# A change to a kernel

A Trainium2 kernel in raw Bass. Each change is traced through the code before it is run; then its result is given, and at the end why.

## The inputs

The reference program's inputs, by name, type and shape:

~~~text
x: float32 [6250, 128]
src: int32 [106250]
dst: int32 [106250]
edge_attr_20: float32 [106250, 20]
edge_weight: float32 [106250]
L0_gnn_W: float32 [128, 128]
L0_gnn_b: float32 [128]
L0_gnn_gamma: float32 [128]
L0_gnn_beta: float32 [128]
L1_gnn_W_in2f: float32 [128, 128]
L1_gnn_W_f1: float32 [128, 20]
L1_gnn_b_f1: float32 [128]
L1_gnn_W_f2: float32 [128, 128]
L1_gnn_b_f2: float32 [128]
L1_gnn_W_o1: float32 [128, 128]
L1_gnn_b_o1: float32 [128]
L1_gnn_W_o2: float32 [128, 128]
L1_gnn_b_o2: float32 [128]
L2_gnn_theta_w: float32 [4, 128, 128]
L2_gnn_theta_b: float32 [4, 128]
L2_gnn_phi_w: float32 [4, 128, 128]
L2_gnn_phi_b: float32 [4, 128]
L3_gnn_W1: float32 [128, 128]
L3_gnn_b1: float32 [128]
L3_gnn_W2: float32 [128, 128]
L3_gnn_b2: float32 [128]
~~~

## The kernel

This version passes the check below. Parts that the changes do not touch are left out, as marked.

~~~python
import concourse.bass as bass
from concourse import mybir
from contextlib import ExitStack
P = 128
N = 6250
E = 106250
F = 128
K_ATTR = 20
NT = -(-N // P)
N_PAD = NT * P
GROUP = 7
SIZES = [6] * 7 + [5, 2]
# ... lines 13 to 16 left out
HALF = 16
T = -(-E // (P * UNROLL)) * UNROLL
# ... lines 19 to 23 left out
BUFS = 4
SPAN = BUFS * HALF
ROUNDS = T // SPAN
QUAD = 4
CQ = HALF // QUAD
ACCS = 4
TB = -(-T // P)
# ... lines 31 to 34 left out
ALPHA = 0.01
SMU_S = 2.0 ** 0.5 * 2.5 * (1 - ALPHA)
SMU_G = (1 - ALPHA) / SMU_S
ROW_SUM = E_PAD
ROW_MAX = E_PAD + 1
LAYERS = 4
KA = QUAD * K_ATTR + 1
NW = 5 + 2 * LAYERS
COLS = 32
OWN = 28
BATCH = (COLS - OWN) * P
LAST = T // COLS - 1
CHUNKS = 7
# ... lines 48 to 53 stand in the diff
assert ONE + N_PAD < 0x7F00 and BATCH % SPREAD == 0
assert sum(SIZES) == NT and max(SIZES) <= GROUP and T % BLOCK == 0 and E < E_PAD
def pieces(n, per):
    return [(t, min(per, n - t)) for t in range(0, n, per)]
def gnn_kernel(nc, x, src, dst, edge_attr, edge_weight, w0, b0, gamma, beta, w_in2f, w_f1, b_f1,
               w_f2, b_f2, w_o1, b_o1, w_o2, b_o2, theta_w, theta_b, phi_w, phi_b, w1, b1, w2, b2, out):
    f32, i32, u32, bf16 = mybir.dt.float32, mybir.dt.int32, mybir.dt.uint32, mybir.dt.bfloat16
    i16 = mybir.dt.int16
    ALU = mybir.AluOpType
    ACT = mybir.ActivationFunctionType
    ds = bass.ds
    ctx = ExitStack()
    with ctx:
        def sb(name, shape, dt=f32):
            return ctx.enter_context(nc.sbuf_tensor(name, shape, dt))
        def dram(name, shape, dt=f32):
            return nc.dram_tensor(name, shape, dt, kind="Internal").ap()
        cleared = []
        def sem(name, phase=True):
            s = ctx.enter_context(nc.semaphore(name))
            if phase:
                cleared.append(s)
            return s
        def wait(eng, s, value):
            if not isinstance(value, int) or value > 0:
                eng.wait_ge(s, value)
        def hold(eng, s, value):
            if not isinstance(value, int) or value > 0:
                eng.wait_ge(s, value)
                if not isinstance(value, int):
                    eng.sem_inc(held[eng.engine], 1)
        table = dram("table", (N_PAD, F))
        run_rows = dram("run_rows", (E_PAD + 2, F))
        fill_rows = dram("fill_rows", (E_PAD + N_PAD, F))
        attr_pad = dram("attr_pad", (E_PAD, K_ATTR))
# ... lines 89 to 94 stand in the diff
        fill_view = fill_rows[0:E_PAD, :].rearrange("(p t) f -> p (t f)", t=T)
        XF = sb("XF", [P, NT * F])
        TF = sb("TF", [P, NT * F])
        X = XF[:, :].rearrange("p (t f) -> p t f", t=NT)
        TBL = TF[:, :].rearrange("p (t f) -> p t f", t=NT)
        BASE = sb("BASE", [P, NT, F])
        HT = BASE[:, :, :].rearrange("p a b -> p (a b)")
        KEEP = sb("KEEP", [P, T])
        RESET = sb("RESET", [P, T])
        WEIGHT = sb("WEIGHT", [P, T])
        SRCF = sb("SRCF", [P, T])
        SCAT = sb("SCAT", [P, T])
        ident = sb("ident", [P, P])
# ... lines 108 to 112 left out
        iota_i = sb("iota_i", [P, P], i32)
        iota_pi = sb("iota_pi", [P, 1], i32)
        Z = sb("Z", [P, NT * F // 2])
        zeros = Z[:, 0:HALF * F]
        neutral = sb("neutral", [2, F])
        no_node = sb("no_node", [1, BLOCK])
        WORK = sb("WORK", [P, 4 * HALF * F])
        RUN = WORK[:, :].rearrange("p (b t f) -> p b t f", b=BUFS, t=HALF)
        FILL = WORK[:, 2 * HALF * F:].rearrange("p (h t f) -> p h t f", h=2, t=HALF)
# ... lines 122 to 125 left out
        SRC, DP, LOI, HII = (field(k, i32) for k in range(4))
# ... lines 127 to 132 left out
        idx_sum = sb("idx_sum", [P, NT], i32)
        idx_max = sb("idx_max", [P, NT], i32)
        idx_first = sb("idx_first", [P, NT], i32)
        seg = sb("seg", [P, 4])
        idx_patch = sb("idx_patch", [P, 1], i32)
        first_dst = sb("first_dst", [P, 1], i32)
# ... lines 139 to 144 left out
        stage = sb("stage", [P, BUFS, HALF], i32)
        G = Z[:, HALF * F:HALF * F + 8 * F].rearrange("p (a f) -> p a f", f=F)
        carry_t = sb("carry_t", [P, 2, P])
        patch = sb("patch", [P, 2, F])
# ... lines 149 to 156 left out
        WT = sb("WT", [P, 2, F])
# ... lines 158 to 162 left out
        WE = sb("WE", [P, LAYERS, 2 * F])
        W12 = sb("W12", [P, 2, F])
        cols = sb("cols", [P, 6])
        rowb = sb("rowb", [1, 4 + 2 * LAYERS, F])
# ... lines 167 to 170 left out
        wf1 = sb("wf1", [P, K_ATTR])
        W1Q = sb("W1Q", [KA, QUAD, F])
        W21Q = sb("W21Q", [KA, QUAD, F])
        pick_one = sb("pick_one", [1, KA])
        AF = sb("AF", [P, 2 * CQ * KA])
        AT = AF[:, :].rearrange("p (h q k) -> p h q k", h=2, q=CQ)
        ATT = sb("ATT", [KA, 4, P])
        GH = FT[:, :, 0:QUAD * P]
        HX = BASE[:, 0:2 * QUAD, :]
        MSG = BASE[:, 2 * QUAD:4 * QUAD, :].rearrange("p (s j) f -> p s j f", s=2)
        SAME = BASE[:, 4 * QUAD:8 * QUAD, :].rearrange("p (s j) f -> p s j f", s=4)
# ... lines 182 to 187 stand in the diff
        KEYS = S[:, 0:NT * SPREAD // 2]
        KEYS_I = S[:, 0:NT * SPREAD // 2].bitcast(i16).rearrange("p (t e) -> p t e", t=NT)
        EKEYS_I = AF[:, 0:BATCH].bitcast(i16).rearrange("p (h e) -> p h e", h=2)
        EKEYS = AF[:, 0:BATCH].bitcast(bf16).rearrange("p (h e) -> p h e", h=2)
        banks = [ctx.enter_context(nc.psum_tensor(f"bank{i}", [P, 1024], f32)) for i in range(4)]
        def gsl(g, first=0, n=None):
            a = STARTS[g] + first
            return slice(a, a + (SIZES[g] if n is None else n))
        def group_rows(ap, g):
            return ap[gsl(g).start * P:gsl(g).stop * P, :].rearrange("(t p) f -> p t f", p=P)
        def bank(i, n=1):
            return banks[i // 2][:, i % 2 * 512:(i % 2 + n) * 512]
# ... lines 200 to 204 left out
        loads_s, loads_a, consts = sem("loads_s"), sem("loads_a"), sem("consts")
        order_v, order_p, order_a = sem("order_v"), sem("order_p"), sem("order_a")
        pe_done, cp_done = sem("pe_done"), sem("cp_done")
        blocks_ready, blocks_out = sem("blocks_ready"), sem("blocks_out")
        hot, counted = sem("hot"), sem("counted")
        ht_scaled, ht_turned = sem("ht_scaled"), sem("ht_turned")
        src_turned, src_sb = sem("src_turned"), sem("src_sb")
        staged, reduced = sem("staged"), sem("reduced")
        stored = [sem(f"stored{i}") for i in range(BUFS)]
        zeroed = [sem(f"zeroed{i}") for i in range(2)]
        rows_in = [sem(f"rows_in{i}") for i in range(2)]
        fill_in = [sem(f"fill_in{i}") for i in range(2)]
        attr_in = [sem(f"attr_in{i}") for i in range(2)]
        acc_in = [sem(f"acc_in{i}") for i in range(2)]
        spread, compared = sem("spread"), sem("compared")
        attr_turned, attr_sb = sem("attr_turned"), sem("attr_sb")
# ... lines 221 to 227 stand in the diff
        turned, turned_sb = sem("turned"), sem("turned_sb")
        projected, table_ready, evicted = sem("projected"), sem("table_ready"), sem("evicted")
        table_out = sem("table_out")
        agg_turned, agg_sb, agg_projected = sem("agg_turned"), sem("agg_sb"), sem("agg_projected")
# ... lines 232 to 237 stand in the diff
        rows_landed = [sem(f"rows_landed{i}", phase=False) for i in range(2)]
        patched = sem("patched", phase=False)
        firsts = sem("firsts", phase=False)
        x_in = sem("x_in", phase=False)
        added = [sem(f"added{k}", phase=False) for k in range(ACCS)]
        class Total:
            gathers = [0] * SLOTS
            rows = [0, 0]
            patches = 0
        total = Total()
        def clear():
            with nc.Block() as block:
                @block.sync
                def _(sp):
# ... lines 252 to 254 left out
                def _(act):
# ... lines 256 to 258 left out
                def _(pe):
                    for s in cleared[2::3]:
                        pe.sem_clear(s)
        class Steps:
            def __init__(self, eng, s):
                self.eng, self.s, self.n = eng, s, 0
# ... lines 265 to 267 left out
            def join(self):
                wait(self.eng, self.s, self.n)
# ... lines 270 to 272 left out
        with nc.Block() as block:
            @block.gpsimd
            def _(pool):
# ... lines 276 to 284 left out
                pool.affine_select(out=ident[:], in_=ones[:], compare_op=ALU.is_equal, fill=0.0,
# ... lines 286 to 291 left out
            def _(dve):
# ... lines 293 to 295 left out
                dve.memset(no_node[:], float(2 * N_PAD))
# ... lines 297 to 301 left out
            def _(sp):
# ... lines 303 to 319 left out
            def _(act):
# ... lines 321 to 334 left out
                for k, b in enumerate([b_f2, b_o2, b1, b2]):
                    load(rowb[:, k, :], b.rearrange("(a n) -> a n", a=1))
                load(rowb[:, 4:4 + LAYERS, :], theta_b.rearrange("(a l) n -> a l n", a=1))
                load(rowb[:, 4 + LAYERS:, :], phi_b.rearrange("(a l) n -> a l n", a=1))
                act.wait_ge(loads_a, n)
        clear()
        with nc.Block() as block:
            @block.tensor
            def _(pe):
                for k in range(NW):
                    wait(pe, cp_done, k - 3)
                    nc.tensor.transpose(bank(k % 4)[:, 0:F], raw[:, k, :], ident[:]).then_inc(pe_done, 1)
                for k in range(3):
                    nc.tensor.matmul(bank(4)[:, k * F:(k + 1) * F], ones[0:1, :], rowb[:, 1 + k, :],
                                     start=True, stop=True)
                for l in range(LAYERS):
                    for k, first in ((4 + l, True), (4 + LAYERS + l, False)):
                        m = nc.tensor.matmul(bank(5)[:, l * F:(l + 1) * F], ones[0:1, :], rowb[:, k, :],
                                             start=first, stop=not first)
# ... lines 354 to 356 left out
                for j in range(QUAD):
                    nc.tensor.transpose(bank(j)[0:KA, 0:F], WB[:, j, :], ident[:])
                    nc.tensor.matmul(bank(4 + j)[0:KA, 0:F] if j > 1 else bank(j)[0:KA, F:2 * F],
                                     WB[:, j, :], WF2L[:], start=True, stop=False)
                    m = nc.tensor.matmul(bank(4 + j)[0:KA, 0:F] if j > 1 else bank(j)[0:KA, F:2 * F],
                                         pick_one[:], rowb[:, 0, :], start=False, stop=True)
                m.then_inc(pe_done, 1)
            @block.scalar
            def _(act):
                for k in range(NW):
                    act.wait_ge(pe_done, k + 1)
                    p = bank(k % 4)[:, 0:F]
                    if k < 2:
                        last = act.copy(WT[:, k, :], p)
                    elif k in (2, 4):
                        g, lin = (WF2G, WF2L) if k == 2 else (WO2G, WO2L)
                        act.activation(g[:], p, ACT.Copy, scale=SMU_G)
                        last = act.activation(lin[:], p, ACT.Copy, scale=ALPHA)
                    elif k == 3:
                        last = act.copy(WO1[:], p)
                    else:
                        which, l = divmod(k - 5, LAYERS)
                        last = act.copy(WE[:, l, 0:F] if which == 0 else BASE[:, l, :], p)
                    last.then_inc(cp_done, 1)
                act.wait_ge(pe_done, NW + 1)
                act.copy(bias_o2[:], bank(4)[:, 0:F])
                act.copy(bias_g[:, :, :].rearrange("p a b -> p (a b)"), bank(4)[:, F:3 * F])
                act.copy(bias_e[:, :, :].rearrange("p a b -> p (a b)"), bank(5))
                act.wait_ge(pe_done, NW + 2)
                for j in range(QUAD):
                    act.copy(W1Q[:, j, :], bank(j)[0:KA, 0:F])
                    act.copy(W21Q[:, j, :], bank(4 + j)[0:KA, 0:F] if j > 1 else bank(j)[0:KA, F:2 * F])
                act.activation(cols[:, 5:6], cols[:, 4:5], ACT.Copy, scale=SMU_S)
            @block.gpsimd
            def _(pool):
# ... lines 392 to 401 left out
            def _(dve):
# ... lines 403 to 406 left out
                st.did(dve.tensor_copy(SRCF[:], SRC[:, 0:T]))
# ... lines 408 to 425 left out
                st.did(dve.tensor_tensor(SRC_HI[:, 0:T], SRCF[:], SRC_LO[:, 0:T], ALU.subtract))
                st.did(dve.tensor_tensor(seg[:, 3:4], seg[:, 3:4], seg[:, 0:1], ALU.add))
                st.did(dve.tensor_single_scalar(SCAT[:], SRCF[:], float(ONE), ALU.add))
# ... lines 429 to 440 left out
        SRC_T = WORK[:, first_free:first_free + TB * P].bitcast(bf16)
        assert first_free + TB * P <= 4 * (T + 8)
        srct = SRC_T[:, 0:2 * TB * P].rearrange("t (k b p) -> t k b p", k=2, b=TB)
        KEY_T = WORK[:, 9 * (T + 8):9 * (T + 8) + TB * P // 2].bitcast(i16)
        assert 9 * (T + 8) + TB * P // 2 <= 4 * HALF * F
        keyt = KEY_T[:, :].rearrange("t (b p) -> t b p", b=TB)
# ... lines 447 to 479 left out
        def turn_features(pe, g, b, source=None):
            for t in range(SIZES[g]):
                m = nc.tensor.transpose(bank(b + t // 4)[:, t % 4 * P:(t % 4 + 1) * P],
                                        FE[:, g % 2, t, :] if source is None else source(t), ident[:])
            return m
        def copy_turned(act, g, b):
            act.wait_ge(turned, g + 1)
            wait(act, projected, g - 1)
            for t, n in pieces(SIZES[g], 4):
                i = act.copy(FT[:, g % 2, t * P:(t + n) * P], bank(b + t // 4)[:, 0:n * P])
            i.then_inc(turned_sb, 1)
        def store_table(sp):
            for g in range(NG):
                sp.wait_ge(table_ready, g + 1)
                sp.dma_start(group_rows(table, g), TBL[:, gsl(g), :]).then_inc(table_out, 16)
# ... lines 495 to 497 left out
        with nc.Block() as block:
            @block.vector
            def _(dve):
                st = Steps(dve, order_v)
                le, tile, upto, last, first, has, root, node = (tmpn[:, k, :] for k in range(8))
# ... lines 503 to 553 left out
                st.then(dve.tensor_copy(first, bank(7)[:, 0:NT]))
                dve.tensor_tensor(deg[:], last_pad[:, 1:NT + 1], first, ALU.subtract).then_inc(cp_done, 1)
# ... lines 556 to 569 left out
                st.then(dve.tensor_single_scalar(last, last_pad[:, 1:NT + 1], -1.0, ALU.add))
                for o, row in ((idx_sum, ROW_SUM), (idx_max, ROW_MAX)):
                    st.then(dve.tensor_single_scalar(le, last, -float(row), ALU.add))
                    st.then(dve.tensor_tensor(le, le, has, ALU.mult))
                    st.then(dve.tensor_single_scalar(le, le, float(row), ALU.add))
                    st.then(dve.tensor_copy(o[:], le))
                st.then(dve.tensor_single_scalar(node, node, float(E_PAD), ALU.add))
                st.then(dve.tensor_tensor(le, first, node, ALU.subtract))
# ... lines 578 to 585 left out
            def _(pe):
# ... lines 587 to 599 left out
                                         start=t == 0, stop=t == BLOCKS - 1)
                m.then_inc(counted, 1)
                pe.wait_ge(cp_done, 1)
                nc.tensor.matmul(bank(7)[:, 0:NT], upper[:], deg[:], start=True, stop=True)
                nc.tensor.matmul(bank(7)[:, 64:64 + NT], ones[:], deg[:], start=True, stop=True)
                nc.tensor.matmul(bank(6)[:, 0:P], cont_cols[:, 0, :], ident[:], start=True, stop=True)
                nc.tensor.matmul(bank(6)[:, P:2 * P], cont_cols[:, 1, :], ident[:], start=True,
                                 stop=True).then_inc(pe_done, 1)
                first_product(0)
                for k in range(3 * TB):
                    which, b = divmod(k, TB)
                    w = min(P, T - b * P)
# ... lines 612 to 617 stand in the diff
                nc.tensor.matmul(bank(7)[:, 0:NT], G[:, 0, :], last_pad[:, 1:NT + 1], start=True, stop=False)
                nc.tensor.matmul(bank(7)[:, 0:NT], G[:, 1, :], last_pad[:, 0:NT], start=False,
                                 stop=True).then_inc(pe_done, 1)
                for g in range(NG):
                    pe.wait_ge(ht_scaled, g + 1)
                    wait(pe, table_ready, g - 1)
                    turn_features(pe, g, 2 + 2 * (g % 2),
                                  lambda t: HT[:, (STARTS[g] + t) * P:(STARTS[g] + t + 1) * P])\
                        .then_inc(ht_turned, 1)
            @block.scalar
            def _(act):
                def first_rows(g):
                    act.wait_ge(projected, g + 1)
                    for t, n in pieces(SIZES[g], 4):
                        i = act.activation(HT[:, (STARTS[g] + t) * P:(STARTS[g] + t + n) * P],
                                           bank(4 + t // 4)[:, 0:n * P], ACT.Identity, bias=cols[:, 0:1])
                    i.then_inc(evicted, 1)
                for g in range(NG):
                    node_norm(act, g)
                    if g > 0:
                        first_rows(g - 1)
                    copy_turned(act, g, 2)
                    if g > 0:
                        continue
                    for k in range(3 * TB):
                        which, b = divmod(k, TB)
# ... lines 644 to 649 stand in the diff
                act.wait_ge(bn_done, 1)
                for g in range(NG):
                    h = HT[:, STARTS[g] * P:(STARTS[g] + SIZES[g]) * P]
                    act.activation(h, h, ACT.Identity, bias=bnp[:, 6:7], scale=bnp[:, 4:5])\
                        .then_inc(ht_scaled, 1)
                act.wait_ge(cp_done, 3)
                act.activation(tmpn[:, 6, :], deg[:], ACT.Sqrt, bias=ones[:, 0:1]).then_inc(order_a, 1)
            @block.gpsimd
            def _(pool):
                pool.wait_ge(blocks_ready, 1)
                pool.wait_ge(blocks_out, 32)
                for k, tiles in enumerate(splits):
# ... lines 662 to 665 left out
                    total.rows[k] += 16 * len(tiles)
            @block.sync
            def _(sp):
                n = 0
                def store(o, i):
                    nonlocal n
                    sp.dma_start(o, i).then_inc(loads_s, 16)
                    n += 16
                sp.dma_start(dst_blocks[0:P * BLOCKS, :].rearrange("(p t) e -> p (t e)", p=P),
                             DSTF[:, 0:T]).then_inc(blocks_out, 16)
                sp.dma_start(dst_blocks[P * BLOCKS:, :], no_node[:]).then_inc(blocks_out, 16)
                store(run_rows[ROW_SUM:ROW_SUM + 1, :], zeros[0:1, 0:F])
                store(run_rows[ROW_MAX:ROW_MAX + 1, :], neutral[0:1, :])
                store(attr_pad.rearrange("e k -> (e k)")[0:E * K_ATTR].rearrange("(a b) -> a b", a=50),
                      edge_attr.rearrange("e k -> (e k)").rearrange("(a b) -> a b", a=50))
                store(attr_pad[E:E + P, :], zeros[:, 0:K_ATTR])
                left = E_PAD - E - P
                if left > 0:
                    store(attr_pad[E + P:E_PAD, :], zeros[0:left, 0:K_ATTR])
                for k in range(ACCS):
                    rows = acc_dram[k].rearrange("(p t) f -> p (t f)", p=P)
# ... lines 687 to 692 stand in the diff
                for k in range(2):
                    rows = src_rows[k, :].rearrange("(t p) -> t p", p=P)
                    full = T // P
                    store(rows[0:full * P, :].rearrange("(b t) p -> t b p", t=P), srct[:, k, 0:full, :])
                    store(rows[full * P:T, :], srct[0:T - full * P, k, full, :])
                store_table(sp)
                sp.wait_ge(loads_s, n)
                sp.wait_ge(table_out, 16 * NG)
        clear()
        def update(block, index, base, post, norm_x, weights, finish, before=None, scatter=False, save=False):
            before = before or {}
# ... lines 704 to 715 left out
            def _(pool):
# ... lines 717 to 734 left out
            def _(dve):
# ... lines 736 to 756 left out
            def _(act):
# ... lines 758 to 776 left out
            def _(pe):
                if "pe" in before:
                    before["pe"](pe)
                for g in range(NG):
# ... lines 781 to 787 left out
                    for k, weight in enumerate(weights):
                        for t in range(SIZES[g]):
                            first = 2 + 2 * (k if len(weights) > 1 else g % 2)
                            m = nc.tensor.matmul(bank(first + t // 4)[:, t % 4 * F:(t % 4 + 1) * F],
                                                 FT[:, g % 2, t * P:(t + 1) * P], weight,
                                                 start=True, stop=True)
                    m.then_inc(projected, 1)
            @block.sync
            def _(sp):
                if "sp" in before:
                    before["sp"](sp)
                if save:
                    for g in range(NG):
                        save_x(sp, g, rows_used)
                store_table(sp)
                sp.wait_ge(table_out, 16 * NG)
# ... lines 804 to 813 stand in the diff
            tail = ((0, 8), (8, 6), (14, 2)) if leaders else ((0, 8), (8, 4), (12, 4))
            stored_all = [16 * ROUNDS] * (BUFS - 1) + [16 * (ROUNDS - 1 + len(tail))]
            def pool_part(pool):
                def body(it, first=False):
                    for j in range(SPAN):
                        b, k = j // HALF, j % HALF
                        if k == 0:
                            c = it * BUFS + b
# ... lines 822 to 828 stand in the diff
                            .then_inc(landed[j % SLOTS], 16)
                body(0, first=True)
                pool.addr_align(256, max_nops=8)
                with pool.Fori(1, ROUNDS) as it:
                    body(it)
                for b in range(BUFS):
                    pool.wait_ge(stored[b], stored_all[b])
                pool.indirect_dma_start(patch[:, 0, :], None, run_rows, table_row(run_rows, idx_patch[:]))\
                    .then_inc(patched, 16)
                pool.wait_ge(cp_done, 2)
                pool.indirect_dma_start(run_rows, table_row(run_rows, idx_patch[:]), patch[:, 1, :], None)\
                    .then_inc(patched, 16)
                hold(pool, patched, pbase + 32)
            def act_part(act):
                def indices(c, b):
                    wait(act, reduced, (c - BUFS + 1) * HALF)
                    act.copy(stage[:, b, :], SRCF[:, ds(c * HALF, HALF)]).then_inc(staged, 1)
                def rows_out(m, h):
                    act.wait_ge(oh_used, m * CHUNKS)
                    wait(act, e_turned, m - 1)
                    act.copy(TOT[:, h, 0:BATCH], bank(2 + h)[:, 0:BATCH]).then_inc(e_copied, 1)
# ... lines 850 to 864 stand in the diff
                    with act.Fori(1, ROUNDS) as it:
                        body(it)
                    return
                for n in range(3):
# ... lines 869 to 874 stand in the diff
                    mixed(it)
                mixed(ROUNDS - 1, last=True)
            def dve_part(dve, st):
                st.then(dve.memset(RUN[:, BUFS - 1, HALF - 1, :], neutral_value))
                if hybrid:
                    st.did(dve.tensor_copy(bank(6)[:, 0:LOW * KW], KEYS[:, 0:LOW * KW]))
                    st.did(dve.tensor_copy(bank(7)[:, 0:(CHUNKS - LOW) * KW], KEYS[:, LOW * KW:CHUNKS * KW]))
                    st.join()
                    for n in range(2):
                        for g in range(NG):
                            dve.wait_ge(split, n * NG + g + 1)
                            dve.tensor_tensor(TBL[:, gsl(g), :], TBL[:, gsl(g), :], PIECES[n][:, gsl(g), :],
# ... lines 887 to 894 left out
                    dve.tensor_tensor(OHOT[:, (h * CHUNKS + c) % 2, :, :].rearrange("p k (a e) -> p k a e", e=SPREAD),
                                      EKEYS[:, 1 - h, :].rearrange("p (a e) -> p a e", e=SPREAD).unsqueeze(1)
                                      .to_broadcast(shape),
                                      keys(c).unsqueeze(2).to_broadcast(shape),
                                      ALU.is_equal).then_inc(onehot, 1)
                def body(it, first=False, last=False):
                    for j in range(SPAN):
                        b, k = j // HALF, j % HALF
                        h, slot = j // COLS, j % COLS
                        t = it * SPAN + j
                        row = RUN[:, b, k, :]
                        if hybrid and slot >= OWN and not (first and h == 0):
# ... lines 907 to 913 stand in the diff
                        wait(dve, reduced, t)
                        bp, kp = (b, k - 1) if k else ((b - 1) % BUFS, HALF - 1)
                        dve.scalar_tensor_tensor(RUN[:, b, k, :], RUN[:, bp, kp, :], scale[:, ds(t, 1)],
                                                 row, op0, op1).then_inc(reduced, 1)
                        if hybrid and slot < QUAD * CHUNKS and slot % QUAD == QUAD - 1 and not (last and h == 1):
                            one_hot(it, h, slot // QUAD)
                        if leaders:
                            q = j // QUAD
                            if j % QUAD == 0:
                                dve.wait_ge(spread, it * (SPAN // QUAD) + q + 1)
                                wait(dve, compared, t - QUAD)
                            dve.scalar_tensor_tensor(FT[:, 0, j % (2 * QUAD) * P:(j % (2 * QUAD) + 1) * P]
                                                     if j % (2 * QUAD) < GROUP else NR[:, 0, 0, :],
                                                     bank(q % 2)[:, j % QUAD * P:(j % QUAD + 1) * P],
                                                     SRCF[:, ds(t, 1)], lower[:], ALU.is_equal, ALU.mult,
                                                     accum_out=SCAT[:, ds(t, 1)]).then_inc(compared, 1)
                body(0, first=True)
# ... lines 931 to 933 left out
                body(ROUNDS - 1, last=True)
# ... lines 935 to 943 left out
                dve.tensor_tensor(patch[:, 1, :], patch[:, 0, :], bank(1)[:, 0:P], op1).then_inc(cp_done, 1)
                if "table" in back:
# ... lines 946 to 948 left out
                if leaders:
                    trash = G[:, :, :].rearrange("p a f -> p (a f)")[:, 0:T]
                    st.then(dve.tensor_single_scalar(seg[:, 3:4], iota_p[:], float(N_PAD), ALU.add))
                    st.did(dve.tensor_single_scalar(SCAT[:], SCAT[:], 1.0, ALU.is_equal))
                    st.did(dve.tensor_scalar(trash, SRCF[:], seg[:, 3:4], None, ALU.subtract))
# ... lines 954 to 956 left out
            def pe_part(pe):
# ... lines 958 to 965 left out
                if leaders:
# ... lines 967 to 970 left out
                def turn_rows(m, h):
                    pe.wait_ge(e_copied, m)
                    pe.wait_ge(reduced, (m - 1) * COLS + 1)
                    for q in range(COLS - OWN):
                        i = nc.tensor.transpose(bank(4 + h)[:, q * P:(q + 1) * P], TOT[:, h, q * P:(q + 1) * P],
                                                ident[:])
                    i.then_inc(e_turned, 1)
                def gather_rows(m, h, first=False):
                    for c in range(CHUNKS):
# ... lines 980 to 987 left out
                        if c == 0 and not first:
                            turn_rows(m - 1, 1 - h)
                if hybrid:
                    pe.wait_ge(split, 3 * NG)
                    gather_rows(1, 1, first=True)
# ... lines 993 to 998 left out
                nc.tensor.transpose(bank(0)[:, 0:P], RUN[:, BUFS - 1, HALF - 1, :], ident[:]).then_inc(pe_done, 1)
                pe.wait_ge(cp_done, 1)
                nc.tensor.transpose(bank(1)[:, 0:P], carry_t[:, 1, :], ident[:]).then_inc(pe_done, 1)
                pe.wait_ge(cp_done, 2)
            def sp_part(sp):
                def load_src(c, h):
                    hold(sp, spread, (c - 1) * CQ)
                    sp.dma_start(SROW[:, h, :], src_rows[:, ds(c * HALF * P, HALF * P)]).then_inc(rows_in[h], 16)
                def store(c, b, first, n):
                    hold(sp, reduced, c * HALF + first + n)
                    sp.dma_start(run_view[:, ds((c * HALF + first) * F, n * F)],
                                 RUN[:, b, first:first + n, :].rearrange("p t f -> p (t f)")).then_inc(stored[b], 16)
                def load_keys(m, h):
# ... lines 1012 to 1017 stand in the diff
                        if "table" in back:
                            sp.dma_start(TBL[:, gsl(g), :], group_rows(table, g)).then_inc(tbl_back, 16)
                        if "x" in back:
                            sp.dma_start(X[:, gsl(g), :], group_rows(x_rows, g)).then_inc(x_back, 16)
                def body(it, last=False):
                    for b in range(BUFS):
                        c = it * BUFS + b
                        if hybrid and b % 2 == 1 and not last:
                            load_keys(it * 2 + b // 2 + 2, b // 2)
                        if hybrid and b == BUFS - 1 and last:
                            restore()
                        if leaders:
                            if not (last and b == BUFS - 1):
                                load_src(c + 1, (b + 1) % 2)
                            hold(sp, zeroed[b % 2], it * (8 * BUFS) + 16 * (b // 2))
                            hold(sp, reduced, c * HALF + HALF // 2)
                            sp.dma_start(fill_view[:, ds(c * HALF * F, HALF * F)], zeros[:])\
                                .then_inc(zeroed[b % 2], 16)
                        if last and b == BUFS - 1:
                            for first, n in tail:
# ... lines 1038 to 1043 stand in the diff
                    load_keys(1, 1)
                body(0)
                sp.addr_align(256, max_nops=8)
                with sp.Fori(1, ROUNDS - 1) as it:
                    body(it)
                body(ROUNDS - 1, last=True)
                for b in range(BUFS):
                    sp.wait_ge(stored[b], stored_all[b])
                    if leaders:
                        sp.wait_ge(zeroed[b % 2], 16 * ITERS)
                if "table" in back:
                    sp.wait_ge(tbl_back, 16 * NG)
# ... lines 1056 to 1058 left out
        def layer(maximum, index, post, norm_x, weights, finish, times=0, runs=1, leaders=False,
                  scatter=False, back=(), save=False):
            before = passing(maximum, times, total.patches + times * 32, leaders, back)
            base = [total.rows[s] + times * 16 * sum(SIZES[s::2]) for s in range(2)]
# ... lines 1063 to 1065 left out
            for k in range(SLOTS):
                total.gathers[k] += runs * 16 * turns(k, leaders)
            total.patches += runs * 32
            for s in range(2):
                total.rows[s] += runs * 16 * sum(SIZES[s::2])
# ... lines 1071 to 1087 left out
        def plain_rows(act, g):
            for t, n, ps in products(g):
                i = act.copy(TBL[:, gsl(g, t, n), :], ps)
# ... lines 1091 to 1096 left out
        def edgeconv_rows(bias, theta_bank=2, phi_bank=4):
# ... lines 1098 to 1102 left out
            def on_a(act, g):
                for t, n, ps in products(g, theta_bank):
                    i = act.copy(TBL[:, gsl(g, t, n), :], ps)
                i.then_inc(table_ready, 1)
            return on_v, on_a
        layer(False, idx_sum, post_gcn(None), True, [WT[:, 1, :]], (None, plain_rows), leaders=True,
# ... lines 1109 to 1111 left out
        with nc.Block() as block:
            @block.gpsimd
            def _(pool):
                pool.indirect_dma_start(HX[:, 2 * QUAD - 1, :], None, table,
                                        bass.IndirectOffsetOnAxis(first_dst[:].bitcast(u32), 0))\
                    .then_inc(patched, 16)
                def body(it):
                    for j in range(UNROLL):
                        h, a = j // HALF, j % ACCS
                        if j % HALF == 0:
                            hold(pool, staged, it * 2 + h + 1)
                        n = it * (16 * UNROLL // ACCS) + 16 * (j // ACCS)
                        hold(pool, added[a], n)
                        if j % QUAD == 0:
                            hold(pool, totalled, it * QI + j // QUAD + 1)
                        pool.indirect_dma_start(
                            acc_dram[a],
                            bass.IndirectOffsetOnAxis(stage[:, h, j % HALF:j % HALF + 1].bitcast(u32), 0),
# ... lines 1130 to 1136 left out
            def _(sp):
                def fill(c, h, part, used):
                    n = HALF // 2
                    hold(sp, expanded, used)
                    sp.dma_start(FILL[:, h, part * n:(part + 1) * n, :].rearrange("p t f -> p (t f)"),
                                 fill_view[:, ds((c * HALF + part * n) * F, n * F)]).then_inc(fill_in[h], 16)
                def body(it):
                    for h in range(2):
                        c = it * 2 + h
                        fill(c, h, 0, (c - 2) * HALF + HALF // 2)
                        hold(sp, attr_turned, (c - 1) * CQ)
                        sp.dma_start(AT[:, h, :, 0:KA - 1],
                                     attr_view[:, ds(c * HALF * K_ATTR, HALF * K_ATTR)]
                                     .rearrange("p (q k) -> p q k", q=CQ)).then_inc(attr_in[h], 16)
                        hold(sp, spread, (c - 1) * CQ)
                        sp.dma_start(SROW[:, h, :], src_rows[:, ds(c * HALF * P, HALF * P)])\
                            .then_inc(rows_in[h], 16)
                        fill(c, h, 1, (c - 1) * HALF)
# ... lines 1155 to 1158 left out
            def _(pe):
                def turn(it, q):
# ... lines 1161 to 1165 left out
                    nc.tensor.transpose(bank(0)[0:KA, 0:P], AT[:, h, k, :], ident[:])\
# ... lines 1167 to 1201 left out
                def body(it, first=False, last=False):
                    for q in range(QI):
                        if not last or q + 2 < QI:
                            turn(it, q + 2)
                            spread_src(it, q + 2)
                        if not last or q + 1 < QI:
                            hide(it, q + 1)
                        filters(it, q)
                        if not first or q > 0:
# ... lines 1211 to 1219 left out
                body(0, first=True)
                with pe.Fori(1, ITERS - 1) as it:
                    body(it)
                body(ITERS - 1, last=True)
                sum_same(ITERS - 1, QI - 1)
            @block.scalar
            def _(act):
                def copy_attr(it, q):
# ... lines 1228 to 1230 left out
                    act.copy(ATT[:, q % 4, :], bank(0)[0:KA, 0:P]).then_inc(attr_sb, 1)
# ... lines 1232 to 1237 left out
                def copy_totals(it, q):
# ... lines 1239 to 1242 left out
                    act.copy(TOT[:, q % 2, :], bank(1)).then_inc(totalled, 1)
                def body(it, first=False, last=False):
                    for q in range(QI):
                        if q % CQ == 0:
                            h = q // CQ
                            for a in range(ACCS):
                                wait(act, added[a], (it * 2 + h - 1) * (16 * HALF // ACCS))
                            act.copy(stage[:, h, :], SCAT[:, ds(it * UNROLL + h * HALF, HALF)])\
                                .then_inc(staged, 1)
                        if not last or q + 2 < QI:
                            copy_attr(it, q + 2)
                        if not last or q + 1 < QI:
                            gelu(it, q + 1)
                        if not first or q > 0:
# ... lines 1257 to 1263 left out
                body(0, first=True)
                with act.Fori(1, ITERS - 1) as it:
                    body(it)
                body(ITERS - 1, last=True)
                copy_totals(ITERS - 1, QI - 1)
            @block.vector
            def _(dve):
                dve.wait_ge(patched, total.patches + 16)
                def expand(it, q):
                    n = it * QI + q
                    h = q // CQ % 2
                    for j in range(QUAD):
# ... lines 1276 to 1280 left out
                        dve.scalar_tensor_tensor(HX[:, s, :], HX[:, s - 1 if s else 2 * QUAD - 1, :],
                                                 KEEP[:, ds(t, 1)], FILL[:, h, k, :], ALU.mult, ALU.add)\
# ... lines 1283 to 1286 left out
                        dve.scalar_tensor_tensor(SAME[:, q % 4, j, :],
                                                 bank(6 + q % 2)[:, j * P:(j + 1) * P], SRCF[:, ds(t, 1)],
                                                 lower[:], ALU.is_equal, ALU.mult).then_inc(compared, 1)
                def message(it, q):
# ... lines 1291 to 1294 left out
                    for j in range(QUAD):
                        dve.scalar_tensor_tensor(MSG[:, q % 2, j, :],
                                                 bank(4 + q % 2)[:, j * F:(j + 1) * F],
                                                 WEIGHT[:, ds(n * QUAD + j, 1)], HX[:, q % 2 * QUAD + j, :],
                                                 ALU.mult, ALU.mult).then_inc(messaged, 1)
                def body(it, last=False):
                    for q in range(QI):
                        if not last or q + 1 < QI:
# ... lines 1303 to 1308 left out
                body(ITERS - 1, last=True)
        clear()
        total.patches += 16
# ... lines 1312 to 1325 left out
        with nc.Block() as block:
            @block.gpsimd
            def _(pool):
                pool.iota(KEYS_I, [[P, NT], [0, SPREAD]], base=ONE, channel_multiplier=1)
            @block.sync
            def _(sp):
                def table_rows(g):
                    save_x(sp, g, var_ready)
                    sp.wait_ge(table_ready, g + 1)
                    sp.dma_start(group_rows(table, g), TBL[:, gsl(g), :]).then_inc(table_out, 16)
# ... lines 1336 to 1348 left out
            def _(dve):
# ... lines 1350 to 1379 left out
            def _(pe):
                for g in range(NG + 2):
# ... lines 1382 to 1398 left out
                    if g >= 2:
# ... lines 1400 to 1402 left out
                        for k, first in enumerate((6, 0)):
                            for t in range(SIZES[b]):
                                m = nc.tensor.matmul(bank(first + t // 4)[:, t % 4 * F:(t % 4 + 1) * F],
# ... lines 1406 to 1417 left out
            def _(act):
                for g in range(NG + 2):
                    s = g % 2
                    if g < NG:
                        act.wait_ge(agg_turned, g + 1)
                        for t, n in pieces(SIZES[g], 4):
                            i = act.copy(NR[:, s, t:t + n, :].rearrange("p t f -> p (t f)"),
# ... lines 1425 to 1441 left out
        with nc.Fori(0, LAYERS - 1) as l:
            layer(True, idx_max, post_edgeconv(False), False,
                  [WE_flat[:, ds((2 * l + 2 + k) * F, F)] for k in range(2)],
                  edgeconv_rows(bias_flat[:, ds((l + 1) * F, F)]), times=l, runs=LAYERS - 1)
        layer(True, idx_max, post_edgeconv(True), True, [W12[:, 0, :]], (gcn_rows, None), back=("x",), save=True)
        layer(False, idx_sum, post_gcn(0), False, [W12[:, 1, :]], (gcn_rows, None), back=("table",))
        last = passing(False, 0, total.patches, back=("table", "x"))
        base = list(total.rows)
        with nc.Block() as block:
            @block.gpsimd
            def _(pool):
                last["pool"](pool)
# ... lines 1454 to 1462 left out
            def _(dve):
                st = Steps(dve, order_v)
                last["dve"](dve, st)
# ... lines 1466 to 1475 left out
            def _(act):
                last["act"](act)
            @block.tensor
            def _(pe):
                last["pe"](pe)
            @block.sync
            def _(sp):
                last["sp"](sp)
# ... lines 1484 to 1507 left out
~~~

## The check

Each version is built for the chip and then run in the instruction-level simulator with its race detector on. The run must end, and the outputs must be finite and agree with the reference within bounds. A version can fail by a data race, a semaphore race, a deadlock, NaN or inf, wrong values, a read of memory that it has not written, or a refusal by the build. The simulator fills memory that was never written with NaN and refuses most reads of bytes that still belong to an earlier tile.

## Change 1, to the kernel above

~~~diff
--- before.py
+++ after.py
@@ -48,6 +48,9 @@
 PART = NT // CHUNKS
 SPREAD = 32
 LOW = 4
+SOLO = HALF - 1
+SHARE = P // 2
+REGS = 16
 ONE = 0x3F80
 assert T % SPAN == 0 and SPAN == 2 * SLOTS
 assert SPAN == 2 * COLS and COLS == SLOTS and PART * CHUNKS == NT and QUAD * CHUNKS <= OWN < COLS
@@ -89,6 +92,7 @@
         src_rows = dram("src_rows", (2, T * P), bf16)
         src_keys = dram("src_keys", (T * P,), i16)
         x_rows = dram("x_rows", (N_PAD, F))
+        solo_rows = dram("solo_rows", (T // COLS, P), i32)
         dst_blocks = dram("dst_blocks", (P * BLOCKS + 1, BLOCK))
         acc_dram = [dram(f"acc{k}", (N_PAD + P, F)) for k in range(ACCS)]
         run_view = run_rows[0:E_PAD, :].rearrange("(p t) f -> p (t f)", t=T)
@@ -182,6 +186,7 @@
         TOT = sb("TOT", [P, 2, QUAD * F])
         S = sb("S", [P, 2 * HALF * P // 2])
         SROW = S[0:2, :].bitcast(bf16).rearrange("p (h n) -> p h n", h=2)
+        SOLO_I = rowb[0:1, 0:2, :].bitcast(i32)
         PIECES = [v.bitcast(bf16).rearrange("p (t f) -> p t f", t=NT)
                   for v in (XF[:, 0:NT * F // 2], XF[:, NT * F // 2:NT * F], Z[:, :])]
         OHOT = TF[:, 0:2 * PART * BATCH // 2].bitcast(bf16).rearrange("p (s k e) -> p s k e", s=2, k=PART)
@@ -221,7 +226,7 @@
         hidden, gelu_done, filtered = sem("hidden"), sem("gelu_done"), sem("filtered")
         expanded, messaged = sem("expanded"), sem("messaged")
         summed, totalled = sem("summed"), sem("totalled")
-        held = {e.engine: sem(f"held_{n}") for n, e in (("sp", nc.sync), ("pool", nc.gpsimd))}
+        held = {e.engine: sem(f"held_{n}") for n, e in (("sp", nc.sync), ("pool", nc.gpsimd), ("act", nc.scalar))}
         based, bn_ready, bn_root, bn_done = sem("based"), sem("bn_ready"), sem("bn_root"), sem("bn_done")
         rows_used, var_ready, std_ready = sem("rows_used"), sem("var_ready"), sem("std_ready")
         norm_ready, feat_ready = sem("norm_ready"), sem("feat_ready")
@@ -232,6 +237,8 @@
         split, reduced_once = sem("split"), sem("reduced_once")
         keys_in = [sem(f"keys_in{i}") for i in range(2)]
         onehot, oh_used = sem("onehot"), sem("oh_used")
+        solo_in = [sem(f"solo_in{i}") for i in range(2)]
+        solo_sp, solo_act = ([sem(f"solo_{n}{i}") for i in range(2)] for n in ("sp", "act"))
         e_copied, e_turned = sem("e_copied"), sem("e_turned")
         x_saved, x_back, tbl_back = sem("x_saved"), sem("x_back"), sem("tbl_back")
         landed = [sem(f"landed{i}", phase=False) for i in range(SLOTS)]
@@ -612,6 +619,8 @@
                     wait(pe, src_sb, k)
                     nc.tensor.transpose(bank(1)[0:w, 0:P], (SRC_HI, SRC_LO, SCAT)[which][:, b * P:b * P + w],
                                         ident[:]).then_inc(src_turned, 1)
+                pe.wait_ge(src_sb, 3 * TB)
+                nc.tensor.transpose(bank(1)[0:T // COLS, 0:P], SRCF[:, SOLO:T:COLS], ident[:]).then_inc(src_turned, 1)
                 for g in range(1, NG):
                     first_product(g)
                 pe.wait_ge(cp_done, 2)
@@ -644,6 +653,8 @@
                         w = min(P, T - b * P)
                         act.wait_ge(src_turned, k + 1)
                         act.copy(srct[0:w, which, b, :] if which < 2 else keyt[0:w, b, :], bank(1)[0:w, 0:P]).then_inc(src_sb, 1)
+                    act.wait_ge(src_turned, 3 * TB + 1)
+                    act.copy(patch[0:T // COLS, 0, :].bitcast(i32), bank(1)[0:T // COLS, 0:P]).then_inc(src_sb, 1)
                 first_rows(NG - 1)
                 act.wait_ge(bn_ready, 1)
                 act.activation(bnp[:, 2:3], bnp[:, 2:3], ACT.Sqrt).then_inc(bn_root, 1)
@@ -687,6 +698,8 @@
                     for a, w in pieces((NT + 1) * F, HALF * F):
                         store(rows[:, a:a + w], zeros[:, 0:w])
                 sp.wait_ge(src_sb, 3 * TB)
+                sp.wait_ge(src_sb, 3 * TB + 1)
+                store(solo_rows[:, :], patch[0:T // COLS, 0, :].bitcast(i32))
                 rows = src_keys.rearrange("(t p) -> t p", p=P)
                 store(rows[0:T // P * P, :].rearrange("(b t) p -> t b p", t=P), keyt[:, 0:T // P, :])
                 store(rows[T // P * P:T, :], keyt[0:T % P, T // P, :])
@@ -804,10 +817,17 @@
                 if save:
                     sp.wait_ge(x_saved, 16 * NG)
         def turns(k, leaders):
-            return T // COLS if leaders or k < OWN else 1
+            return T // COLS if leaders or (k < OWN and k != SOLO) else 1
         def passing(maximum, times, pbase, leaders=False, back=()):
             base = [total.gathers[k] + times * (16 * turns(k, leaders)) for k in range(SLOTS)]
             hybrid = not leaders
+            def alone(eng, regs, m, h, first, n, s):
+                b = 2 * h
+                for a in range(first, first + n, REGS):
+                    eng.reg_load(regs, SOLO_I[0:1, h, a:a + REGS])
+                    for k in range(REGS):
+                        row = eng.snap(regs[k], min_val=0, max_val=N_PAD - 1)
+                        eng.dma_start(RUN[a + k:a + k + 1, b, SOLO, :], table[ds(row, 1), :]).then_inc(s, 16)
             scale = RESET if maximum else KEEP
             op0, op1 = (ALU.add, ALU.max) if maximum else (ALU.mult, ALU.add)
             neutral_value = -BIG if maximum else 0.0
@@ -822,7 +842,7 @@
                             hold(pool, staged, c + 1)
                             hold(pool, stored[b], it * 16)
                             hold(pool, reduced, (c - 1) * HALF)
-                        if hybrid and j % COLS >= OWN and not (first and j < COLS):
+                        if hybrid and (j % COLS >= OWN or j % COLS == SOLO) and not (first and j < COLS):
                             continue
                         pool.indirect_dma_start(RUN[:, b, k, :], None, table,
                                                 table_row(table, stage[:, b, k:k + 1]))\
@@ -850,15 +870,20 @@
                 def body(it):
                     for b in range(BUFS):
                         indices(it * BUFS + b, b)
+                regs = [act.alloc_register(f"row_act{total.patches}_{k}") for k in range(REGS)] if hybrid else []
+                def solo(it, h):
+                    hold(act, solo_in[1 - h], it * 16 + 16)
+                    hold(act, stored[2 - 2 * h], (it + h) * 16)
+                    alone(act, regs, it * 2 + h + 1, 1 - h, SHARE, P - SHARE, solo_act[1 - h])
                 def mixed(it, first=False, last=False):
                     for h in range(1 if first else 0, 2):
                         c = it * BUFS + 2 * h + 2
                         more = not (last and h == 1)
+                        rows_out(it * 2 + h, h)
                         if more:
                             indices(c, (2 * h + 2) % BUFS)
-                        rows_out(it * 2 + h, h)
-                        if more:
                             indices(c + 1, (2 * h + 3) % BUFS)
+                            solo(it, h)
                 body(0)
                 if not hybrid:
                     act.addr_align(256, max_nops=8)
@@ -869,6 +894,7 @@
                     for g in range(NG):
                         wait(act, reduced_once, (n - 1) * NG + g + 1 if n else 0)
                         act.copy(PIECES[n][:, gsl(g), :], TBL[:, gsl(g), :]).then_inc(split, 1)
+                solo(0, 0)
                 mixed(0, first=True)
                 act.addr_align(256, max_nops=8)
                 with act.Fori(1, ROUNDS - 1) as it:
@@ -907,7 +933,10 @@
                             if slot == OWN:
                                 dve.wait_ge(e_turned, it * 2 + h)
                             row = bank(4 + h)[:, (slot - OWN) * P:(slot - OWN + 1) * P]
-                        elif hybrid and slot >= OWN:
+                        elif hybrid and slot == SOLO and not (first and h == 0):
+                            dve.wait_ge(solo_sp[h], (it + h) * (16 * SHARE))
+                            dve.wait_ge(solo_act[h], (it + h) * (16 * (P - SHARE)))
+                        elif hybrid and (slot >= OWN or slot == SOLO):
                             dve.wait_ge(landed[slot], base[slot] + 16)
                         else:
                             dve.wait_ge(landed[slot], base[slot] + it * 32 + 16 * (h + 1))
@@ -1012,6 +1041,13 @@
                     hold(sp, onehot, (m - 2) * CHUNKS)
                     sp.dma_start(EKEYS_I[:, h, :], src_keys[ds((m * COLS + OWN) * P, BATCH)]
                                  .rearrange("(a n) -> a n", a=1).to_broadcast([P, BATCH])).then_inc(keys_in[h], 16)
+                    sp.dma_start(SOLO_I[:, h, :], solo_rows[ds(m, 1), :]).then_inc(solo_in[h], 16)
+                regs = [sp.alloc_register(f"row_sp{total.patches}_{k}") for k in range(REGS)] if hybrid else []
+                def solo(it, h, part):
+                    if part == 0:
+                        hold(sp, solo_in[1 - h], it * 16 + 16)
+                        hold(sp, stored[2 - 2 * h], (it + h) * 16)
+                    alone(sp, regs, it * 2 + h + 1, 1 - h, part * (SHARE // 2), SHARE // 2, solo_sp[1 - h])
                 def restore():
                     sp.wait_ge(oh_used, LAST * CHUNKS)
                     for g in range(NG):
@@ -1038,6 +1074,8 @@
                                 store(c, b, first, n)
                         else:
                             store(c, b, 0, HALF)
+                        if hybrid and not (last and b >= 2):
+                            solo(it, b // 2, b % 2)
                 if leaders:
                     load_src(0, 0)
                 else:
~~~

### Trace

1. The diff in order.
   - Constants: SOLO=15, SHARE=64, REGS=16.
   - DRAM `solo_rows` (26, 128) i32, with T=832 and ROUNDS=13, since E/(128·32) rounds up to 26.
   - `SOLO_I`, an i32 view of `rowb[0:1, 0:2, :]`.
   - A `held` semaphore for act, plus `solo_in`, `solo_sp`, `solo_act`, two each.
   - PE: one more transpose into bank(1). ACT: its copy into `patch`. SP: its store.
   - `turns`: slot 15 is 1 when hybrid. `alone`: register loads and one-row DMAs.
   - Pool: skips slot 15 after the first half.
   - ACT: `solo` added, `rows_out` moved before `indices`.
   - DVE: new waits at slot 15.
   - SP: key loads extended, `solo` after each store.

2. Setup data. `SRCF[:, SOLO:T:COLS]` names columns 15, 47, ..., 815, which is 26. The transpose gives `bank(1)[0:26, 0:128]`, so row m, column p is the source of tile column 32m+15 at partition p. PE first waits `src_sb` 21, so the last earlier copy out of bank(1) has finished. ACT waits `src_turned` 22 and converts to int32 in `patch[0:26, 0, :]`. SP waits `src_sb` 22 before the store, counts it in `loads_s`, and waits for that total. The source is fp32 in an SBUF tile and the output lies in PSUM, legal for a transpose. `stage` is later converted from the same SRCF, so values agree.

3. Does `rowb` still have a reader? Rows 0 and 1 feed the bias matmuls of the second block, whose results are copied to `bias_o2`, `bias_g`, `W1Q`, `W21Q` there. The first `load_keys` comes several blocks later. No later printed line reads `rowb`.

4. Index loads. `load_keys(m, h)` now also writes `SOLO_I[:, h, :]` from `solo_rows[m]` and adds 16 to `solo_in[h]`. `load_keys(1,1)` precedes `body(0)`. Then round it issues m=2it+2 at b=1 and m=2it+3 at b=3. `solo(it,h)` uses m=2it+h+1 and slot 1-h. Trips: (0,0) is m=1, slot 1, value 16. (0,1) is m=2, slot 0, value 16. (11,1) is m=24, slot 0, value 192. (12,0) is m=25, slot 1, value 208. The last loads are m=24 and 25 in round 11, so all are met.

5. Can the load of m+2 overwrite indices that ACT has not yet read? `onehot` alone does not order this, since it counts DVE work of an earlier half. SP, however, reaches `load_keys(2it+2, 0)` only after `store(4it, 0)`, which holds `reduced` at 64it+16. That includes step 64it+15, where DVE waited `solo_act[0]` for it·1024, so ACT's DMAs and the register loads before them are over. At b=3 the store of b=2 holds 64it+48, past step 47. The same argument orders `solo_in` increments with ACT's waits. Closed.

6. Destination. `alone` writes `RUN[a+k:a+k+1, 2*h', 15, :]` with h'=1-h. For (0,0) this is b=2, j=47, slot 15 of half 1, matching m=1. For (0,1) it is b=0 of round 1, j=15, m=2. SP covers partitions 0..31 and 32..63, ACT 64..127. Each DMA adds 16, so 64·16=1024 per engine and half. DVE waits `(it+h)*1024`: at it=0,h=1, 1024; at it=1,h=0, 1024; at it=12,h=1, 13312. The batches match.

7. Is the old contents of that row still in use? Its store is covered by `stored[2-2h]` at (it+h)·16. The next recurrence step also reads `RUN[b,15]` as the previous row, which `stored` does not prove. With old chunk c'=4it+2h-2, that step is number (c'+1)·16, done when `reduced` is 64it+32h-15. ACT has just run `indices(c+1)`, which waits (4it+2h)·16 = 64it+32h. SP has just held at least 64it+32h+16. Both are larger. For ACT's `solo(0,0)` there is no old row. Closed on both engines, on ACT thanks to the new position after `indices`.

8. Could a later batch fill an earlier wait? ACT's next batch on `solo_act[0]`, in (it,1), starts after `reduced` 64it+32, beyond the DVE wait at step 64it+15. The next on `solo_act[1]`, in (it,0), starts after 64it, beyond step 64it-17. SP starts later still. The Trainium skill warns about DMAs sharing a semaphore under a partial count, but here only the full batch total is awaited.

9. Pool and counts. In `body(0, first=True)` slot 15 is gathered at j=15 and skipped at j=47, then skipped in every later round. DVE at first, h=0 falls to `landed[15] >= base+16`. `turns` gives 1, so totals and `times` offsets match. The leader pass keeps 26.

10. Does the ACT reorder stall? With m=2it+h, `rows_out(m)` needs `oh_used` 7m, from one-hots issued in half m-1. That half needs chunks 2m-2 and 2m-1, and chunks to 2m+1 were staged before mixed step m. It also needs e rows from `rows_out(m-1)` and solo rows from mixed step m-2, all earlier. `indices(2m+3)` needs `reduced` 32m, the end of half m-1. `stored` of chunk 2m-2 needs 32m-16. First trip: `rows_out(1)` needs one-hots of half 0, whose chunks 0 and 1 were staged by `body(0)`. Last trip: (12,0) runs `solo`, (12,1) only `rows_out`. `rows_out` took no protection from the `indices` waits: TOT is guarded by `e_turned` and the bank by `oh_used`.

11. SP order. At chunk 2m+1 the second quarter is issued after `reduced` 32m+32, while DVE needs it at step 32m+47. `store` of chunk 2m+2 needs that step and comes after. `last and b >= 2` skips the nonexistent m=26. No cycle.

12. Operands. The DMAs move fp32 rows DRAM to SBUF on SP and ACT without cast, plain HWDGE. Each register value passes through `snap`. ACT and SP each allocate 16 registers per hybrid pass under distinct names; the Trainium skill does not state a register limit, and padding values of SRC lie in left-out lines. Four printed hybrid passes make 64 names per engine, the one open build question. Nine semaphores are added (`held` one, `solo_in` two, `solo_sp` two, `solo_act` two make seven on recount).

13. Weighing: no fault appears in the printed lines. The riskiest new access is ACT's DMA into `RUN[64:128, b, 15]`, closed by `wait(act, reduced, (c - BUFS + 1) * HALF)` ahead of `solo` together with the hold on `stored[2-2h]` in it. The residual risk is register capacity at build. The forecast is that the version passes.

Verdict before the run: it passes the check (chance of passing: 75 in 100).

### Result

The version passed the check.

## Why change 1 passed

A near version failed with a semaphore race:

~~~text
SemaphoreRace: DVE (I-9605) waits for semaphore $173 solo_act >= 1024, which can be met by Activation (I-10707) (incremented it to 16), Activation (I-10714) (incremented it to 32), Activation (I-10721) (incremented it to 48), Activation (I-10728) (incremented it to 64), Activation (I-10735) (incremented it to 80), Activation (I-10742) (incremented it to 96), Activation (I-10749) (incremented it to 112), Activation (I-10756) (incremented it to 128), Activation (I-10763) (incremented it to 144), Activation (I-10770) (incremented it to 160), Activation (I-10777) (incremented it to 176), Activation (I-10784) (incremented it to 192), Activation (I-10791) (incremented it to 208), Activation (I-107 [cut]
~~~

From that version to this one:

~~~diff
--- before.py
+++ after.py
@@ -239,5 +239,5 @@
         onehot, oh_used = sem("onehot"), sem("oh_used")
         solo_in = [sem(f"solo_in{i}") for i in range(2)]
-        solo_sp, solo_act = sem("solo_sp"), sem("solo_act")
+        solo_sp, solo_act = ([sem(f"solo_{n}{i}") for i in range(2)] for n in ("sp", "act"))
         e_copied, e_turned = sem("e_copied"), sem("e_turned")
         x_saved, x_back, tbl_back = sem("x_saved"), sem("x_back"), sem("tbl_back")
@@ -875,5 +875,5 @@
                     hold(act, solo_in[1 - h], it * 16 + 16)
                     hold(act, stored[2 - 2 * h], (it + h) * 16)
-                    alone(act, regs, it * 2 + h + 1, 1 - h, SHARE, P - SHARE, solo_act)
+                    alone(act, regs, it * 2 + h + 1, 1 - h, SHARE, P - SHARE, solo_act[1 - h])
                 def mixed(it, first=False, last=False):
                     for h in range(1 if first else 0, 2):
@@ -935,6 +935,6 @@
                             row = bank(4 + h)[:, (slot - OWN) * P:(slot - OWN + 1) * P]
                         elif hybrid and slot == SOLO and not (first and h == 0):
-                            dve.wait_ge(solo_sp, (it * 2 + h) * (16 * SHARE))
-                            dve.wait_ge(solo_act, (it * 2 + h) * (16 * (P - SHARE)))
+                            dve.wait_ge(solo_sp[h], (it + h) * (16 * SHARE))
+                            dve.wait_ge(solo_act[h], (it + h) * (16 * (P - SHARE)))
                         elif hybrid and (slot >= OWN or slot == SOLO):
                             dve.wait_ge(landed[slot], base[slot] + 16)
@@ -1048,5 +1048,5 @@
                         hold(sp, solo_in[1 - h], it * 16 + 16)
                         hold(sp, stored[2 - 2 * h], (it + h) * 16)
-                    alone(sp, regs, it * 2 + h + 1, 1 - h, part * (SHARE // 2), SHARE // 2, solo_sp)
+                    alone(sp, regs, it * 2 + h + 1, 1 - h, part * (SHARE // 2), SHARE // 2, solo_sp[1 - h])
                 def restore():
                     sp.wait_ge(oh_used, LAST * CHUNKS)
~~~

The place most easily broken is DVE's wait for ACT's half of the slot 15 rows. `solo(0, 0)` issues 64 DMAs for half 1, which DVE needs at step 47. `solo(0, 1)` issues 64 more for half 2 once `indices(5, 1)` has seen `reduced` at 32, so both batches can be in flight before step 47.

With one `solo_act`, increments of the second batch could fill DVE's `>= 1024` while rows of the first were missing. The message says this wait can be met by many Activation increments. Its list is cut, so the pairing of these two batches is likely, read from the code.

`solo_act[1 - h]` in ACT and `solo_act[h]` in DVE send the batches to different semaphores. The next user of `solo_act[1]` is `solo(1, 0)`, which follows `indices(7, 3)` and its wait for `reduced` at 64, past step 47. For `solo_act[0]`, ACT's second batch waits for 96, past DVE's step 79.

The deciding rule is on the DMA skill page: two DMAs in flight on one semaphore can satisfy a wait early, so each in-flight slot needs its own. The message agrees.

On a chip. No chip run of this version is shown, and a pass in the simulator leaves that open.

The trace in hindsight. The forecast was right. Step 8 decided it: separate semaphores per half, and the `reduced` waits ahead of each reuse. Its closing remark, "only the full batch total is awaited", is true but does not keep a second batch out of the count; the near version also awaited a full total, 1024, and raced.

One false count, in step 12: "Nine semaphores are added". The sum is 1 + 2 + 2 + 2 = 7, as the same sentence then corrects.

Step 3 names too many results of rows 0 and 1. Row 0 enters `W21Q` and row 1 enters `bias_o2`; `bias_g` comes from rows 2 and 3, and `W1Q` from transposes of `WB` alone. Its conclusion, that no later printed line reads `rowb`, is not affected.

Step 12 left two doubts. The pass settles that the builder accepts the registers of these passes, and that the padding indices in left-out lines caused no failure in this run.

To carry over. When a change splits a row fetch into batches of DMAs prefetched one half ahead, check whether the next batch on the same semaphore can be issued before the consumer has passed its wait for the current one and before the increments of the current one are all in; awaiting the full total does not protect it.
